# Forward transform: ordering of the per-sample scale reload on the Vector engine against earlier uses of that scale

A Trainium2 kernel in raw Bass, reviewed for correctness before it was run.

## The reference

~~~python
import numpy as np
import jax
import jax.numpy as jnp
def _softmax(x, axis=-1):
    return jax.nn.softmax(x, axis=axis)
def _gelu(x):
    return jax.nn.gelu(x, approximate=True)
def _silu(x):
    return jax.nn.silu(x)
def _sigmoid(x):
    return jax.nn.sigmoid(x)
def _layernorm(x, axis=-1, eps=1e-5):
    m = jnp.mean(x, axis=axis, keepdims=True)
    v = jnp.var(x, axis=axis, keepdims=True)
    return (x - m) / jnp.sqrt(v + eps)
def _scatter_add(tgt, idx, src, axis=0):
    return tgt.at[idx].add(src)
def _segment_sum(src, seg, n):
    return jax.ops.segment_sum(src, seg, n)
kernel_name = 'mk_conv_preact_d2_conv_nchw32_a29c12'
def setup_inputs(seed: int = 0):
    np.random.seed(seed)
    _w = jnp.asarray
    def _rec_inputs():
        import jax
        import jax.numpy as jnp
        _gk = jax.random.key(seed)
        x = -0.000125 + 0.9999 * jax.random.normal(jax.random.fold_in(_gk, 1), (16, 32, 256, 256), jnp.float32)
        return x
    x = _rec_inputs()
    def _L0_conv_setup():
        import jax, jax.numpy as jnp
        import numpy as np
        E = 4
        OUT_CH = 32
        IN_CH = 32
        KSIZE = 3
        PAD = 1
        TEMPERATURE = 30.0
        HIDDEN = IN_CH // 4
        def _dyn_conv(x, w):
            def one(xi, wi):
                return jax.lax.conv_general_dilated(xi[None], wi, window_strides=(1, 1), padding=[(PAD, PAD), (PAD, PAD)], dimension_numbers=('NCHW', 'OIHW', 'NCHW'))[0]
            return jax.vmap(one)(x, w)
        key = jax.random.key(seed)
        ks = jax.random.split(key, 6)
        x = jax.random.normal(ks[0], (16, IN_CH, 256, 256), dtype=jnp.float32)
        w_c1 = jax.random.normal(ks[1], (HIDDEN, IN_CH), dtype=jnp.float32) * (2.0 / IN_CH) ** 0.5
        w_c2 = jax.random.normal(ks[2], (E * OUT_CH, HIDDEN), dtype=jnp.float32) * (2.0 / HIDDEN) ** 0.5
        weight1 = jax.random.normal(ks[3], (E, OUT_CH, IN_CH, KSIZE, KSIZE), dtype=jnp.float32)
        weight2 = jax.random.normal(ks[4], (E, OUT_CH, OUT_CH, KSIZE, KSIZE), dtype=jnp.float32)
        weight3 = jax.random.normal(ks[5], (E, OUT_CH, OUT_CH, KSIZE, KSIZE), dtype=jnp.float32)
        return {'x': x, 'w_c1': w_c1, 'w_c2': w_c2, 'weight1': weight1, 'weight2': weight2, 'weight3': weight3}
    _L0_conv_all = _L0_conv_setup()
    _L0_conv_in = {k: v for k, v in _L0_conv_all.items() if k in ('w_c1', 'w_c2', 'weight1', 'weight2', 'weight3', )}
    del _L0_conv_all
    def _L1_conv_setup():
        import jax, jax.numpy as jnp
        import numpy as np
        MODES_H, MODES_W = (32, 32)
        IN_CH, OUT_CH = (32, 32)
        def dht2d(x, is_inverse=False):
            X = jnp.fft.fft2(x)
            h = X.real - X.imag
            if is_inverse:
                h = h / (x.shape[-2] * x.shape[-1])
            return h
        def flip_periodic(x):
            for ax in (-2, -1):
                x = jnp.roll(jnp.flip(x, axis=ax), 1, axis=ax)
            return x
        key = jax.random.key(seed)
        k1, k2, k3 = jax.random.split(key, 3)
        init_std = (2.0 / (IN_CH + OUT_CH)) ** 0.5
        x = jax.random.normal(k1, (16, IN_CH, 256, 256), dtype=jnp.float32)
        weight = init_std * jax.random.normal(k2, (IN_CH, OUT_CH, 2 * MODES_H, 2 * MODES_W), dtype=jnp.float32)
        bias = init_std * jax.random.normal(k3, (OUT_CH, 1, 1), dtype=jnp.float32)
        return {'x': x, 'weight': weight, 'bias': bias}
    _L1_conv_all = _L1_conv_setup()
    _L1_conv_in = {k: v for k, v in _L1_conv_all.items() if k in ('weight', 'bias', )}
    del _L1_conv_all
    return {
        "x": x,
        "L0_conv_w_c1": _L0_conv_in["w_c1"],
        "L0_conv_w_c2": _L0_conv_in["w_c2"],
        "L0_conv_weight1": _L0_conv_in["weight1"],
        "L0_conv_weight2": _L0_conv_in["weight2"],
        "L0_conv_weight3": _L0_conv_in["weight3"],
        "L1_conv_weight": _L1_conv_in["weight"],
        "L1_conv_bias": _L1_conv_in["bias"],
    }
def reference(x, L0_conv_w_c1, L0_conv_w_c2, L0_conv_weight1, L0_conv_weight2, L0_conv_weight3, L1_conv_weight, L1_conv_bias):
    import jax
    import jax.numpy as jnp
    def _L0_conv_ref(x, w_c1, w_c2, weight1, weight2, weight3):
        import jax, jax.numpy as jnp
        import numpy as np
        E = 4
        OUT_CH = 32
        IN_CH = 32
        KSIZE = 3
        PAD = 1
        TEMPERATURE = 30.0
        HIDDEN = IN_CH // 4
        def _dyn_conv(x, w):
            def one(xi, wi):
                return jax.lax.conv_general_dilated(xi[None], wi, window_strides=(1, 1), padding=[(PAD, PAD), (PAD, PAD)], dimension_numbers=('NCHW', 'OIHW', 'NCHW'))[0]
            return jax.vmap(one)(x, w)
        B = x.shape[0]
        gap = x.mean(axis=(2, 3))
        h = jax.nn.relu(gap @ w_c1.T)
        coeff = (h @ w_c2.T).reshape(B, OUT_CH, E)
        coeff = jax.nn.softmax(coeff / TEMPERATURE, axis=2)
        def assemble(w):
            flat = w.reshape(E, OUT_CH, -1)
            agg = jnp.einsum('boe,eoc->boc', coeff, flat)
            return agg.reshape(B, OUT_CH, *w.shape[2:])
        w1 = assemble(weight1)
        w2 = assemble(weight2)
        w3 = assemble(weight3)
        out = _dyn_conv(x, w1)
        out = _dyn_conv(out, w2)
        out = _dyn_conv(out, w3)
        return out
    def _L1_conv_ref(x, weight, bias):
        import jax, jax.numpy as jnp
        import numpy as np
        MODES_H, MODES_W = (32, 32)
        IN_CH, OUT_CH = (32, 32)
        def dht2d(x, is_inverse=False):
            X = jnp.fft.fft2(x)
            h = X.real - X.imag
            if is_inverse:
                h = h / (x.shape[-2] * x.shape[-1])
            return h
        def flip_periodic(x):
            for ax in (-2, -1):
                x = jnp.roll(jnp.flip(x, axis=ax), 1, axis=ax)
            return x
        b, c, h, w = x.shape
        X = dht2d(x)
        Xr = flip_periodic(X)
        ch, cw = (h // 2, w // 2)
        sl_h = slice(ch - MODES_H, ch + MODES_H)
        sl_w = slice(cw - MODES_W, cw + MODES_W)
        Xc = X[:, :, sl_h, sl_w]
        Xrc = Xr[:, :, sl_h, sl_w]
        kernel = weight
        kernel_rev = flip_periodic(weight)
        x_even = (Xc + Xrc) * 0.5
        x_odd = (Xc - Xrc) * 0.5
        total = jnp.einsum('bixy,ioxy->boxy', x_even, kernel) + jnp.einsum('bixy,ioxy->boxy', x_odd, kernel_rev)
        pw_l = (w - 2 * MODES_W) // 2
        pw_r = pw_l + int(w % 2 == 1)
        ph_l = (h - 2 * MODES_H) // 2
        ph_r = ph_l + int(h % 2 == 1)
        total = jnp.pad(total, ((0, 0), (0, 0), (ph_l, ph_r), (pw_l, pw_r)))
        out = dht2d(total, is_inverse=True)
        out = out + bias
        return out
    def _gn(v, G=16, eps=1e-5):
        B_, C_, H_, W_ = v.shape
        g = v.reshape(B_, G, C_ // G, H_, W_)
        m = jnp.mean(g, axis=(2, 3, 4), keepdims=True)
        s = jnp.var(g, axis=(2, 3, 4), keepdims=True)
        return ((g - m) / jnp.sqrt(s + eps)).reshape(v.shape)
    def _ln_c(v, eps=1e-6):
        m = jnp.mean(v, axis=1, keepdims=True)
        s = jnp.var(v, axis=1, keepdims=True)
        return (v - m) / jnp.sqrt(s + eps)
    def _ln_t(v, eps=1e-5):
        m = jnp.mean(v, axis=-1, keepdims=True)
        s = jnp.var(v, axis=-1, keepdims=True)
        return (v - m) / jnp.sqrt(s + eps)
    def _to_tokens(v):
        B_, C_, H_, W_ = v.shape
        return v.reshape(B_, C_, H_ * W_).transpose(0, 2, 1)
    def _from_tokens(t, like):
        B_, C_, H_, W_ = like.shape
        return t.transpose(0, 2, 1).reshape(B_, C_, H_, W_)
    x = x + _L0_conv_ref(_gn(x), L0_conv_w_c1, L0_conv_w_c2, L0_conv_weight1, L0_conv_weight2, L0_conv_weight3)
    x = x + _L1_conv_ref(_gn(x), L1_conv_weight, L1_conv_bias)
    return x
_drawn_inputs = setup_inputs
def setup_inputs(seed=0):
    import zlib
    import numpy as np
    out = dict(_drawn_inputs(seed))
    spreads = {}
    factors = {'L0_conv_w_c1': 37.102,
     'L0_conv_w_c2': 32.198,
     'L1_conv_weight': 64.0,
     'L1_conv_bias': 199.64}
    for name, (base, spread) in spreads.items():
        noise = np.random.default_rng([zlib.crc32(name.encode()), seed]).standard_normal(out[name].shape)
        drawn = base * np.exp(spread * noise) if base else spread * noise
        out[name] = jnp.asarray(drawn.astype(out[name].dtype))
    for name, factor in factors.items():
        out[name] = (out[name] * factor).astype(out[name].dtype)
    return out
~~~

## The kernel before

This version failed with a data race:

~~~text
RaceCondition: Single-core race (core 0)
WRITE(f_scale_now) without proper synchronization with prior op READ(f_scale_now) which is DVE instruction #6834, but this WRITE is only synchronized with DVE instructions through #6830.
Prior Instruction I-4074 : DVE TensorScalarPtr wait:S[f_hi_ready0]>=R[DVE_tmp_4071] out=[dt.float16@f_xl0_set:[[2048, 128], [1024, 2], [1, 512]]] in=[dt.float32@f_xt2_set:[[2048, 128], [1024, 2], [1, 512]], dt.float32@f_scale_now_set+24:[[32, 128], [1, 1]], dt.float16@f_xh0_set:[[2048, 128], [1024, 2], [1, 512]]] op0=AluOpType.mult reverse0=False op1=AluOpType.subtract reverse1=False apply_transpose=False is_tensor_scalar_addr=False is_scalar_tensor_tensor=True is_tensor_tensor_scan=False negate_second_output=False  update:S[f_lo_ready0]++1
Current Instruction I-4088 : DVE TensorCopy out=[dt.float32@f_scale_now_set:[[32, 128], [1, 32]]] in=[dt.float32@f_norm_set:R[DVE_tmp_4093][[1024, 128], [1, 32]]]  update:S[f_now_ready]++1
~~~

Parts that the change does not touch are left out, as marked.

~~~python
import numpy as np
import concourse.bass as bass
from concourse import mybir
from contextlib import ExitStack
P = 128
C = 32
IMG = 256
W2 = IMG + 2
E = 4
TAPS = 9
Q = 4
CHUNK = 2
NCH = 33
SLOTS = 3
CREDIT = 3
WSCALE = 1024.0
HALF = 2.0
TEMP = 30.0
EPS = 1e-5
MW = 3 * 64
def constants():
    c4 = np.arange(P) // 4
# ... lines 23 to 35 left out
NCONST = 5 * P + 8
def build_convs(nc, x, w_c1, w_c2, w1, w2, w3, consts, x1d, stats1_d, S):
    f32, f16 = mybir.dt.float32, mybir.dt.float16
    ALU, ACT, AX = mybir.AluOpType, mybir.ActivationFunctionType, mybir.AxisListType
    experts_d = [w1, w2, w3]
    with ExitStack() as ctx:
        sb = lambda n, s, d=f32: ctx.enter_context(nc.sbuf_tensor(n, s, d))
        ps = lambda n, s, d=f32: ctx.enter_context(nc.psum_tensor(n, s, d))
        sem = lambda n: ctx.enter_context(nc.semaphore(n))
# ... lines 45 to 105 left out
        hi_ready = [sem(f"hi{n}_ready") for n in range(3)]
        lo_ready = [sem(f"lo{n}_ready") for n in range(3)]
        bhi_ready = [sem(f"bhi{n}_ready") for n in range(3)]
        blo_ready = [sem(f"blo{n}_ready") for n in range(3)]
# ... lines 110 to 121 left out
        def _(sp):
# ... lines 123 to 163 left out
            with sp.Fori(0, S) as s:
                nxt = sp.snap((s + 1) % S)
                n0 = sp.snap(s * NCH)
                with sp.Fori(0, 3) as i:
                    ni = sp.snap(n0 + i * 6)
                    for k, buf in ((0, "A"), (1, "B")):
                        g = 1 + k
                        sp.wait_ge(x1_ready, ni + (3 * g + 1) + 1)
                        store_out(buf, s, i * 12 + (6 * g - 4))
                        sp.wait_ge(lo_ready[0], ni + (3 * g + 3) + 1)
                        load_x(buf, s, i * 12 + 6 * (g + 2), 6)
                        load_res(buf, s, i * 12 + (6 * (g + 2) - 4))
                        sp.wait_ge(stat_read, s * 8 + i * 2 + (k + 1))
                        load_stat(buf, nxt, i * 2 + (g + 1))
                for g, buf in ((7, "A"), (8, "B")):
                    sp.wait_ge(x1_ready, n0 + (3 * g + 1) + 1)
                    store_out(buf, s, 6 * g - 4)
                    sp.wait_ge(lo_ready[0], n0 + (3 * g + 3) + 1)
                    load_x(buf, s, 6 * (g + 2), 6 if g == 7 else 4)
                    load_res(buf, s, 6 * (g + 2) - 4)
# ... lines 184 to 232 left out
        def _(pe):
# ... lines 234 to 259 left out
            def conv(n, t, slot, count, first):
                pe.wait_ge(bhi_ready[n], count + (1 + CREDIT))
                pe.wait_ge(blo_ready[n], count + (1 + CREDIT))
                emptied = x1_ready if n == 2 else lo_ready[n + 1]
                pe.wait_ge(emptied, (count if first else count - 1) + 1)
                r, s0, dst = ring[n], slot * CHUNK, bank[n][t % 2]
# ... lines 266 to 357 left out
        def _(dve):
# ... lines 359 to 373 left out
            for n in range(3):
                for counter in (conv_done[n], bhi_ready[n], blo_ready[n]):
                    dve.sem_inc(counter, CREDIT)
                dve.sem_inc(lo_ready[n], 1)
                dve.sem_inc(w_ready[n], 1)
            for counter in (x1_ready, x1_stat, *stored.values()):
# ... lines 380 to 448 left out
            def b_ring(n, slot, count):
                dve.wait_ge(lo_ready[n], count + 1 + 1)
                dve.wait_ge(conv_done[n], count - 2 + CREDIT)
                copy_b(nc.vector.tensor_copy, n, "lo", slot).then_inc(blo_ready[n], 1)
            def lo(n, t, edges, count):
# ... lines 454 to 457 left out
                for b, k, sc in spans(n, edges, base):
# ... lines 459 to 462 left out
                    last = nc.vector.scalar_tensor_tensor(at("Alo"), src[:, b * IMG:(b + k) * IMG].rearrange("p (b w) -> p b w", b=k),
                                                          sc, at("Ahi"), ALU.mult, ALU.subtract)
                last.then_inc(lo_ready[n], 1)
                b_ring(n, slot, count)
            def x1(t, buf, at_block, uses, bn_slot, count):
# ... lines 468 to 552 left out
        def _(pool):
# ... lines 554 to 587 left out
            def normalise(t, buf, at_block, here, count, pb):
                if here is not None:
                    pool.wait_ge(x_here[buf], here)
                pool.wait_ge(lo_ready[0], count + 1)
                pool.wait_ge(conv_done[0], count - 2 + CREDIT)
                pool.wait_ge(bhi_ready[0], count - 1 + CREDIT)
# ... lines 594 to 597 left out
                if t == NCH - 1:
                    nc.gpsimd.memset(ring[0]["Ahi"][:, s0:s0 + CHUNK, :].rearrange("p a b -> p (a b)").bitcast(f32), 0.0).then_inc(hi_ready[0], 1)
                    nc.gpsimd.memset(ring[0]["Alo"][:, s0:s0 + CHUNK, :].rearrange("p a b -> p (a b)").bitcast(f32), 0.0).then_inc(lo_ready[0], 1)
                    return
                src = x_in[buf][:, at_block:at_block + CHUNK, :]
                nc.gpsimd.tensor_scalar(hi, src, norm_now[:, 0:1], norm_now[:, 1:2], ALU.mult, ALU.add).then_inc(hi_ready[0], 1)
                link(nc.gpsimd.tensor_scalar(xn[:], src, norm_now[:, 0:1], norm_now[:, 1:2], ALU.mult, ALU.add), pb)
                pool.wait_ge(hi_ready[0], count + 1)
                nc.gpsimd.tensor_tensor(lo, xn[:], hi, ALU.subtract).then_inc(lo_ready[0], 1)
            def start(k, count, here, pb):
                pool.wait_ge(lo_ready[0], count + 1)
                pool.sem_inc(passed, 1)
                link(nc.gpsimd.tensor_scalar(norm_now[:], norm_next[:], 1.0, None, ALU.mult), pb)
# ... lines 611 to 642 left out
M = 64
KY = 16
# ... lines 645 to 661 left out
NH = M + 1
WAVE = 256.0
XSCALE = 64.0
OFF_W, OFF_BACK = 2 * NH, 2 * NH + 4 * MW2
OFF_GROUP = OFF_BACK + 2 * IMG
OFF_PICK = OFF_GROUP + P
NSPEC = OFF_PICK + C
ROWS = 4
# ... lines 670 to 685 left out
def load_opposite(engine, w, k, wr, here):
    for g in range(2):
        y0 = 32 * g + ROWS * k
        lo, n = M - y0 - ROWS + 1, ROWS if y0 else ROWS - 1
        p = slice(g * M + C, (g + 1) * M)
        engine.dma_start(wr[p, :, 0:n], w[:, :, lo:lo + n, :].rearrange("i o t x -> i o (t x)")).then_inc(here, 16)
        if n < ROWS:
            engine.dma_start(wr[p, :, n], w[:, :, 0, :]).then_inc(here, 16)
def build_forward(nc, x1d, stats_d, spec, f_d, fm_d, w, wt, wr, S):
    f32, f16 = mybir.dt.float32, mybir.dt.float16
    ALU, ACT = mybir.AluOpType, mybir.ActivationFunctionType
    NX = 4
    with ExitStack() as ctx:
        sb = lambda n, s, d=f32: ctx.enter_context(nc.sbuf_tensor("f_" + n, s, d))
        ps = lambda n, s: ctx.enter_context(nc.psum_tensor("f_" + n, s, f32))
        sem = lambda n: ctx.enter_context(nc.semaphore("f_" + n))
        cst = sb("cst", [P, NSPEC])
        part_w = lambda cs, wc: cst[:, OFF_W + (2 * cs + wc) * MW2:OFF_W + (2 * cs + wc + 1) * MW2]
        groupq = cst[:, OFF_GROUP:OFF_GROUP + P]
        pick = cst[:, OFF_PICK:OFF_PICK + C]
        wave = sb("wave", [P, 2, 2, NH], f16)
        mv = sb("mv", [P, S, 2])
        gm = sb("gm", [P, 2, S])
        dev = sb("dev", [P, S])
        raw = sb("raw", [P, S])
        root = sb("root", [P, S])
        var = sb("var", [P, S])
        expo = sb("expo", [P, S])
        ones = sb("ones", [P, P])
        spread = sb("spread", [P, 2, S, C])
        norm = sb("norm", [P, 2, S, C])
        scale_now = sb("scale_now", [P, C])
        rsq = sb("rsq", [P, 2, S, C // 4])
        rs_now = sb("rs_now", [P, 2, C // 4])
        rs_mid = sb("rs_mid", [P, 1])
        xt = [sb(f"xt{i}", [P, 2, 4, IMG]) for i in range(NX)]
        xh = [sb(f"xh{i}", [P, 2, 4, IMG], f16) for i in range(2)]
        xl = [sb(f"xl{i}", [P, 2, 4, IMG], f16) for i in range(2)]
        y = [sb(f"y{i}", [P, 2, 2, 4, M // 2]) for i in range(2)]
        y_mid = sb("y_mid", [P, 2, C])
        fs = [sb(f"fs{i}", [P, 2, 4, P]) for i in range(2)]
        f_mid = sb("f_mid", [C, P])
        b1 = [ps(f"b1{i}", [P, 2, 512]) for i in range(2)]
        b2 = [ps(f"b2{i}", [P, 512]) for i in range(2)]
        bs = [ps(f"bs{i}", [P, 512]) for i in range(2)]
        here, pch, dch, pw, sp_ready, now_ready, prep, norm_ready, rs_ready = (
            sem(n) for n in ("here", "pch", "dch", "pw", "sp_ready", "now_ready", "prep", "norm_ready", "rs_ready"))
        x_here = [sem(f"x_here{i}") for i in range(NX)]
        hi_ready = [sem(f"hi_ready{i}") for i in range(2)]
        lo_ready = [sem(f"lo_ready{i}") for i in range(2)]
        y_ps = [sem(f"y_ps{i}") for i in range(2)]
        y_ready = [sem(f"y_ready{i}") for i in range(2)]
        f_ps = [sem(f"f_ps{i}") for i in range(2)]
        f_ready = [sem(f"f_ready{i}") for i in range(2)]
        f_out = [sem(f"f_out{i}") for i in range(2)]
        mid_ps, mid_ready, mid_out, w_here, w_turned = (
            sem(n) for n in ("mid_ps", "mid_ready", "mid_out", "w_here", "w_turned"))
        block = ctx.enter_context(nc.Block())
        xv = x1d.rearrange("s (a p) c w -> s p a c w", p=P)
        fv = f_d.rearrange("s m (g c) r n -> s (c r) m g n", c=4)
        @block.sync
        def _(sp):
            sp.dma_start(cst[:], spec).then_inc(here, 16)
            sp.dma_start(mv[:], stats_d).then_inc(here, 16)
            def load(s, g):
                sp.dma_start(xt[g % NX][:], xv[s, :, :, 4 * g:4 * g + 4, :]).then_inc(x_here[g % NX], 16)
            for g in range(NX):
                load(0, g)
            for g in range(NX, 8):
                sp.wait_ge(lo_ready[g % 2], 2 * (g // 2 - 1))
                load(0, g)
            with sp.Fori(0, S - 1) as before:
                s = sp.snap(before + 1)
                n = sp.snap(before * 8)
                for g in range(8):
                    sp.wait_ge(lo_ready[g % 2], n + (2 * (g // 2) + 6))
                    load(s, g)
            for b in range(NX):
                sp.wait_ge(x_here[b], 16 * 2 * S)
            for half in range(2):
                sp.wait_ge(f_out[half], 32 * S + 1)
            sp.wait_ge(mid_out, 16 * S + 1)
        @block.tensor
        def _(pe):
            pe.wait_ge(here, 32)
            nc.tensor.matmul(bs[0][:, 0:S], groupq, mv[:, :, 0], start=True, stop=True).then_inc(pw, 1)
            pe.wait_ge(prep, 1)
            nc.tensor.matmul(bs[1][:, 0:S], groupq, var[:], start=True, stop=True).then_inc(pw, 1)
            pe.wait_ge(sp_ready, 1)
            nc.tensor.matmul(bs[0][:, 0:S * C], ones[:], spread[:, 0].rearrange("p s c -> p (s c)"), start=True, stop=True)
            nc.tensor.matmul(bs[1][:, 0:S * C], ones[:], spread[:, 1].rearrange("p s c -> p (s c)"), start=True, stop=True).then_inc(pw, 1)
            def over_h(buf, n):
                pe.wait_ge(lo_ready[buf], n * 2 + 2)
                pe.wait_ge(y_ready[buf], n + 1)
                for c in range(4):
                    for wc in range(2):
                        dst = b1[buf][:, wc, c * NH:(c + 1) * NH]
                        cols = slice(wc * P, (wc + 1) * P)
                        for a in range(2):
                            nc.tensor.matmul(dst, xh[buf][:, a, c, cols], wave[:, 0, a], start=(a == 0), stop=False)
                            nc.tensor.matmul(dst, xh[buf][:, a, c, cols], wave[:, 1, a], start=False, stop=False)
                            last = nc.tensor.matmul(dst, xl[buf][:, a, c, cols], wave[:, 0, a], start=False, stop=(a == 1))
                last.then_inc(y_ps[buf], 1)
            def over_w(buf, n):
                pe.wait_ge(y_ready[buf], n + 2)
                pe.wait_ge(f_ready[buf], n + 1)
                for k in range(4):
                    cs, wc = k // 2, k % 2
                    last = nc.tensor.matmul(b2[buf][:, 0:MW2], y[buf][:, wc, cs].rearrange("p c k -> p (c k)"),
                                            part_w(cs, wc), start=(k == 0), stop=(k == 3))
                last.then_inc(f_ps[buf], 1)
            pe.wait_ge(norm_ready, 1)
            with pe.Fori(0, S) as s:
                with pe.Fori(0, 4) as i:
                    n = pe.snap(s * 4 + i)
                    over_h(0, n)
                    over_h(1, n)
                    over_w(0, n)
                    over_w(1, n)
                pe.wait_ge(mid_ready, s + 1)
                for wc in range(2):
                    last = nc.tensor.matmul(bs[0][0:C, 0:MW2], y_mid[:, wc, :], part_w(0, wc), start=(wc == 0), stop=(wc == 1))
                last.then_inc(mid_ps, 1)
        @block.vector
        def _(dve):
            k = [0]
            def link(ins):
                k[0] += 1
                ins.then_inc(dch, 1)
                dve.wait_ge(dch, k[0])
            for counters in (f_out, f_ps, y_ps, f_ready, y_ready, (mid_ps, mid_ready, mid_out)):
                for counter in counters:
                    dve.sem_inc(counter, 1)
            nc.vector.memset(ones[:], 1.0)
            link(nc.vector.memset(expo[:], -0.5))
            dve.wait_ge(here, 32)
            along = cst[:, 0:2 * NH].rearrange("p (a k) -> p a k", a=2)
            link(nc.vector.tensor_copy(wave[:, 0], along))
            nc.vector.tensor_tensor(wave[:, 1], along, wave[:, 0], ALU.subtract)
            dve.wait_ge(pw, 1)
            link(nc.vector.tensor_copy(gm[:, 0], bs[0][:, 0:S]))
            link(nc.vector.tensor_tensor(dev[:], mv[:, :, 0], gm[:, 0], ALU.subtract))
            link(nc.vector.tensor_tensor(dev[:], dev[:], dev[:], ALU.mult))
            nc.vector.tensor_tensor(var[:], dev[:], mv[:, :, 1], ALU.add).then_inc(prep, 1)
            dve.wait_ge(pw, 2)
            link(nc.vector.tensor_scalar(dev[:], bs[1][:, 0:S], EPS, None, ALU.add))
            link(nc.vector.tensor_tensor(raw[:], gm[:, 0], gm[:, 0], ALU.mult))
            nc.vector.tensor_tensor(raw[:], raw[:], dev[:], ALU.add).then_inc(prep, 1)
            dve.wait_ge(pch, 2)
            link(nc.vector.tensor_tensor(gm[:, 1], gm[:, 1], raw[:], ALU.mult))
            link(nc.vector.tensor_tensor(gm[:, 1], gm[:, 1], root[:], ALU.mult))
            link(nc.vector.tensor_scalar(gm[:, 1], gm[:, 1], 1.0 / (XSCALE * WAVE), None, ALU.mult))
            link(nc.vector.tensor_scalar(gm[:, 0], root[:], XSCALE, None, ALU.mult))
            bc = lambda i: gm[:, i].unsqueeze(2).to_broadcast([P, S, C])
            pb = pick.unsqueeze(1).to_broadcast([P, S, C])
            nc.vector.tensor_tensor(spread[:, 0], bc(0), pb, ALU.mult)
            nc.vector.tensor_tensor(spread[:, 1], bc(1), pb, ALU.mult).then_inc(sp_ready, 1)
            dve.wait_ge(pw, 3)
            link(nc.vector.tensor_copy(norm[:, 0].rearrange("p s c -> p (s c)"), bs[0][:, 0:S * C]))
            link(nc.vector.tensor_copy(norm[:, 1].rearrange("p s c -> p (s c)"), bs[1][:, 0:S * C]))
            for q in range(4):
                for sign in range(2):
                    pq = slice(q * C, (q + 1) * C)
                    last = nc.vector.tensor_scalar(rsq[pq, sign], norm[pq, 1].rearrange("p s (g c) -> p s g c", c=4)[:, :, :, q],
                                                   1.0 - 2 * sign, None, ALU.mult)
            last.then_inc(norm_ready, 1)
            def take_scale(s):
                nc.vector.tensor_copy(scale_now[:], norm[:, 0, bass.ds(s, 1), :].rearrange("p a c -> p (a c)")).then_inc(now_ready, 1)
                dve.wait_ge(now_ready, s + 1)
            def lo(g, j, n):
                dve.wait_ge(hi_ready[g % 2], n * 2 + (j + 1))
                part = lambda t: t[:, :, 2 * j:2 * j + 2, :].rearrange("p a c w -> p a (c w)")
                ch = 4 * g + 2 * j
                nc.vector.scalar_tensor_tensor(part(xl[g % 2]), part(xt[g % NX]), scale_now[:, ch:ch + 1], part(xh[g % 2]),
                                               ALU.mult, ALU.subtract).then_inc(lo_ready[g % 2], 1)
            def take_y(g, n, s):
                buf = g % 2
                dve.wait_ge(y_ps[buf], n + 2)
                dve.wait_ge(f_ps[buf], n + 1)
                if g == 0:
                    dve.wait_ge(mid_ps, s + 1)
                made = b1[buf][:, :, 0:4 * NH].rearrange("p x (c k) -> p x c k", c=4)
                nc.vector.tensor_copy(y_mid[:, :, 4 * g:4 * g + 4], made[:, :, :, NH - 1])
                for wc in range(2):
                    last = nc.vector.tensor_copy(y[buf][:, wc], made[:, wc, :, 0:M].rearrange("p c (t k) -> p t c k", t=2))
                last.then_inc(y_ready[buf], 1)
            def sample(s, last):
                for p in range(4):
                    n = dve.snap(s * 4 + p) if not isinstance(s, int) else s * 4 + p
                    ahead = not (last and p == 3)
                    nx, gx = n + 1, 2 * ((p + 1) % 4)
                    take_y(2 * p, n, s)
                    if ahead:
                        lo(gx, 0, nx)
                    take_y(2 * p + 1, n, s)
                    if ahead:
                        lo(gx, 1, nx)
                        lo(gx + 1, 0, nx)
                        lo(gx + 1, 1, nx)
                    if p == 2 and not last:
                        take_scale(dve.snap(s + 1))
            dve.wait_ge(norm_ready, 1)
            take_scale(0)
            for g in range(2):
                for j in range(2):
                    lo(g, j, 0)
            with dve.Fori(0, S - 1) as s:
                sample(s, False)
            sample(S - 1, True)
        @block.gpsimd
        def _(pool):
            pool.wait_ge(prep, 2)
            nc.gpsimd.tensor_tensor(gm[:, 1], dev[:], expo[:], ALU.pow).then_inc(pch, 1)
            nc.gpsimd.tensor_tensor(root[:], raw[:], expo[:], ALU.pow).then_inc(pch, 1)
            pool.wait_ge(w_here, 5 * 16)
            pool.wait_ge(pch, 2)
            turned = [0]
            def copy(dst, src):
                turned[0] += 1
                nc.gpsimd.tensor_copy(dst, src).then_inc(w_turned, 1)
                pool.wait_ge(w_turned, turned[0])
            turn_rows(copy, wt, wr)
        @block.scalar
        def _(act):
            def hi(g, n, use):
                act.wait_ge(x_here[g % NX], use * 16)
                act.wait_ge(y_ps[g % 2], n + 1)
                for j in range(2):
                    part = lambda t: t[:, :, 2 * j:2 * j + 2, :].rearrange("p a c w -> p a (c w)")
                    ch = 4 * g + 2 * j
                    nc.scalar.activation(part(xh[g % 2]), part(xt[g % NX]), ACT.Copy, scale=scale_now[:, ch:ch + 1]
                                         ).then_inc(hi_ready[g % 2], 1)
            def take_f(g, n, s):
                buf, half, k = g % 2, g // 4, g % 4
                if k == 0:
                    act.wait_ge(f_out[half], s * 32 + 1)
                act.wait_ge(f_ps[buf], n + 2)
                rs = lambda sign: rs_now[:, sign, g:g + 1]
                made = b2[buf][:, 0:MW2].rearrange("p (t n) -> p t n", t=2)
                nc.scalar.activation(fs[half][:, 0, k, :].rearrange("p (t n) -> p t n", t=2), made[:, :, 0:M], ACT.Copy, scale=rs(0))
                nc.scalar.activation(fs[half][:, 1, k, 0:M], made[:, 0, M:0:-1], ACT.Copy, scale=rs(0))
                nc.scalar.activation(fs[half][:, 1, k, M:P], made[:, 1, M:0:-1], ACT.Copy, scale=rs(1)).then_inc(f_ready[buf], 1)
            def store(half, n, s):
                for buf in range(2):
                    act.wait_ge(f_ready[buf], n + 2)
                for m in range(2):
                    act.dma_start(fv[s, :, m, 4 * half:4 * half + 4, :], fs[half][:, m]).then_inc(f_out[half], 16)
            def sample(s, last):
                snap = (lambda v: v) if isinstance(s, int) else act.snap
                nc.scalar.copy(rs_mid[:], gm[:, 1, bass.ds(s, 1)])
                nc.scalar.copy(rs_now[:].rearrange("p t g -> p t (g)"), rsq[:, :, bass.ds(s, 1), :].rearrange("p t s g -> p t (s g)")
                               ).then_inc(rs_ready, 1)
                act.wait_ge(rs_ready, s + 1)
                for p in range(4):
                    n = snap(s * 4 + p)
                    if not (last and p == 3):
                        if p == 3:
                            act.wait_ge(now_ready, s + 2)
                        for buf in range(2):
                            g = 2 * ((p + 1) % 4) + buf
                            hi(g, n + 1, s * 2 + ((p + 1) // 2 + 1))
                    for buf in range(2):
                        take_f(2 * p + buf, n, s)
                    if p % 2:
                        store(p // 2, n, s)
                act.wait_ge(mid_ps, s + 2)
                act.wait_ge(mid_out, s * 16 + 1)
                nc.scalar.activation(f_mid[:].rearrange("c (t n) -> c t n", t=2),
                                     bs[0][0:C, 0:MW2].rearrange("c (t n) -> c t n", t=2)[:, :, 0:M], ACT.Copy,
                                     scale=rs_mid[0:C]).then_inc(mid_ready, 1)
                act.wait_ge(mid_ready, s + 2)
                act.dma_start(fm_d[s], f_mid[:]).then_inc(mid_out, 16)
            for g in range(2):
                act.wait_ge(x_here[g], 16)
            load_weights(act, w, 0, wt, w_here)
            load_opposite(act, w, 0, wr, w_here)
            act.wait_ge(norm_ready, 1)
            act.wait_ge(now_ready, 1)
            for g in range(2):
                hi(g, 0, 1)
            with act.Fori(0, S - 1) as s:
                sample(s, False)
            sample(S - 1, True)
def build_mix(nc, f_d, fm_d, w, t_d, wt, wr, S):
    f32 = mybir.dt.float32
    T = ROWS
    with ExitStack() as ctx:
        sb = lambda n, s: ctx.enter_context(nc.sbuf_tensor("m_" + n, s, f32))
        ps = lambda n, s: ctx.enter_context(nc.psum_tensor("m_" + n, s, f32))
        sem = lambda n: ctx.enter_context(nc.semaphore("m_" + n))
        ft = [sb(f"ft{i}", [P, S, T, M]) for i in range(2)]
        to = [sb(f"to{i}", [P, S, M]) for i in range(2)]
        bank = [[[ps(f"bank{i}{g}{h}", [P, 512]) for h in range(2)] for g in range(2)] for i in range(2)]
        here = [sem(f"here{i}") for i in range(2)]
        wr_here, turned, emptied, passed = (sem(n) for n in ("wr_here", "turned", "emptied", "passed"))
        done = sem("done")
        packed = [sem(f"packed{g}") for g in range(2)]
        gone = [sem(f"gone{g}") for g in range(2)]
        block = ctx.enter_context(nc.Block())
        NCK = M // 2 // T
        re = lambda g: slice(g * M, g * M + C)
        im = lambda g: slice(g * M + C, (g + 1) * M)
        @block.sync
        def _(sp):
            for k in range(NCK):
                buf = k % 2
                if k == 0:
                    sp.sem_inc(here[0], 32)
                if k:
                    sp.wait_ge(turned, k)
                    load_opposite(sp, w, k, wr, wr_here)
                if k >= 2:
                    sp.wait_ge(done, k - 1)
                for g in range(2):
                    y0 = 32 * g + T * k
                    for part, p in ((0, re(g)), (1, im(g))):
                        for t in range(T):
                            sp.dma_start(ft[buf][p, :, t, :], mode_rows(f_d, fm_d, y0 + t, slice(part * M, (part + 1) * M)).rearrange("b i n -> i b n")
                                         ).then_inc(here[buf], 16)
                if k:
                    load_weights(sp, w, k, wt[buf], here[buf])
            for g in range(2):
                sp.wait_ge(gone[g], 16 * NCK)
        @block.tensor
        def _(pe):
            def chunk(buf, n):
                for kx in range(M):
                    half, col = kx // 32, (kx % 32) * S
                    for t in range(T):
                        for g in range(2):
                            pg = slice(g * M, (g + 1) * M)
                            last = nc.tensor.matmul(bank[buf][g][half][t * C:(t + 1) * C, col:col + S], wt[buf][pg, :, t, kx],
                                                    ft[buf][pg, :, t, kx], start=True, stop=True)
                last.then_inc(done, 1)
            with pe.Fori(1, NCK // 2 + 1) as k2:
                for buf in range(2):
                    pe.wait_ge(here[buf], k2 * (18 * 16))
                    pe.wait_ge(turned, k2 * 2 + (buf - 1))
                    pe.wait_ge(emptied, k2 * 2 + (buf - 1))
                    pe.sem_inc(passed, 1)
                    chunk(buf, k2)
        @block.vector
        def _(dve):
            dve.sem_inc(emptied, 2)
            dve.sem_inc(turned, 1)
            def turn(k):
                dve.wait_ge(wr_here, 16 * (2 * k))
                if k >= 2:
                    dve.wait_ge(done, k - 1)
                turn_rows(nc.vector.tensor_copy, wt[k % 2], wr).then_inc(turned, 1)
            def pack(k):
                for g in range(2):
                    dve.wait_ge(done, k + 1)
                    if k:
                        dve.wait_ge(gone[g], 16 * k)
                    for half in range(2):
                        last = nc.vector.tensor_copy(to[g][:, :, 32 * half:32 * half + 32],
                                                     bank[k % 2][g][half][:, 0:32 * S].rearrange("p (x b) -> p b x", b=S))
                    last.then_inc(packed[g] if g == 0 else emptied, 1)
            for k in range(NCK):
                if k + 1 < NCK:
                    turn(k + 1)
                pack(k)
        @block.scalar
        def _(act):
            for k in range(NCK):
                for g in range(2):
                    y0 = 32 * g + k * T
                    if g == 0:
                        act.wait_ge(packed[0], k + 1)
                    else:
                        act.wait_ge(emptied, k + 3)
                    act.dma_start(t_d[:, y0:y0 + T].rearrange("b t o x -> (t o) b x"), to[g][:]).then_inc(gone[g], 16)
def build_inverse(nc, t_d, x1d, bias, spec, out_d, S):
    f32 = mybir.dt.float32
    ALU = mybir.AluOpType
    NB = 4
    with ExitStack() as ctx:
        sb = lambda n, s: ctx.enter_context(nc.sbuf_tensor("i_" + n, s, f32))
        ps = lambda n, s: ctx.enter_context(nc.psum_tensor("i_" + n, s, f32))
        sem = lambda n: ctx.enter_context(nc.semaphore("i_" + n))
        back = sb("back", [P, 2 * IMG])
        back_h, back_w = back[:, 0:IMG], back[:, IMG:2 * IMG]
        bias_bc = sb("bias_bc", [P, C])
        t2 = [sb(f"t2{i}", [P, 16, P]) for i in range(2)]
        tt = sb("tt", [P, 16, M])
        u = [sb(f"u{i}", [P, IMG]) for i in range(2)]
        xt = [sb(f"xt{i}", [P, 2, 4, IMG]) for i in range(NB)]
        ot = [sb(f"ot{i}", [P, 2, 4, IMG]) for i in range(NB)]
        ub = [ps(f"ub{i}", [P, 512]) for i in range(2)]
        ob = [ps(f"ob{i}", [P, 512]) for i in range(4)]
        here, zeroed, u_ps, u_ready, o_ps, o_ready = (sem(n) for n in ("here", "zeroed", "u_ps", "u_ready", "o_ps", "o_ready"))
        t_here = sem("t_here")
        t2_ready = [sem(f"t2_ready{i}") for i in range(2)]
        x_here = [sem(f"x_here{i}") for i in range(NB)]
        gone = [sem(f"gone{i}") for i in range(NB)]
        block = ctx.enter_context(nc.Block())
        xv = x1d.rearrange("s (a p) c w -> s p a c w", p=P)
        ov = out_d.rearrange("s c (a p) w -> s a p c w", p=P)
        @block.sync
        def _(sp):
# ... lines 1087 to 1177 left out
def build(nc, x, w_c1, w_c2, weight1, weight2, weight3, mode_w, bias, consts, spec, out):
    f32, S = mybir.dt.float32, x.shape[0]
    scratch = lambda name, shape: nc.dram_tensor(name, shape, f32, kind="Internal").ap()
# ... lines 1181 to 1185 left out
    with ExitStack() as ctx:
        weights = lambda name: ctx.enter_context(nc.sbuf_tensor(name, [P, C, ROWS, M], f32))
# ... lines 1188 to 1191 left out
_INS = ["x", "L0_conv_w_c1", "L0_conv_w_c2", "L0_conv_weight1", "L0_conv_weight2", "L0_conv_weight3",
        "L1_conv_weight", "L1_conv_bias"]
def kernel(**inputs):
# ... lines 1195 to 1200 left out
    args = [nc.dram_tensor(n, a.shape, mybir.dt.from_np(a.dtype), kind="ExternalInput").ap() for n, a in arrays.items()]
    out = nc.dram_tensor("out", inputs["x"].shape, mybir.dt.float32, kind="ExternalOutput").ap()
# ... lines 1203 to 1206 left out
~~~

## The change

The forward transform keeps one sample's per-channel scales in `scale_now`, which the Scalar engine uses for the fp16 high part and the Vector engine for the fp16 remainder. The Vector engine reloads this buffer for the next sample at `p == 2`, once the last two channel groups of the current sample have been split. The change makes it wait for the completion counters of both remainder buffers before the reload, so every read of the old scales has finished. The rest of the pipeline keeps its schedule.

~~~diff
--- before.py
+++ after.py
@@ -882,8 +882,10 @@
                         lo(gx, 1, nx)
                         lo(gx + 1, 0, nx)
                         lo(gx + 1, 1, nx)
                     if p == 2 and not last:
+                        for buf in range(2):
+                            dve.wait_ge(lo_ready[buf], s * 8 + 8)
                         take_scale(dve.snap(s + 1))
             dve.wait_ge(norm_ready, 1)
             take_scale(0)
             for g in range(2):
~~~

## The check

The check is the build for the chip, then a run in the instruction-level simulator with its race detector on. The run must end, and the outputs must be finite and agree with the reference within bounds. The ways it can end:

A. it passes
B. a data race: two accesses to the same memory (SBUF, PSUM or DRAM) that nothing orders, a PSUM bank conflict among them
C. a semaphore race: a wait that different increments can meet, or an increment or clear that is not ordered with a wait and can change what the wait sees
D. deadlock or hang: instructions wait on each other for ever, whether the build finds the cycle, the simulator stops, or the run times out
E. NaN or inf turns up in an output or on the way
F. wrong values: finite, but they differ from the reference by more than the check allows
G. a read of memory that was never written or still holds another tile's data, or an access out of bounds
H. the build refuses the kernel: no space, an operand or instruction that the hardware rules do not allow, or a check of the builder such as low-precision accumulation
I. the chip stops the program with an error

## The review, before the run

**The reported pair.** The prior read is at `f_scale_now_set+24` with output `xl0`, which is `lo(6, 0, 3)` in sample 0. The write is the copy in `take_scale`. Program order on one engine is not completion; the Trainium skill's "VectorE: DVE Perf Modes" page says the drain between two Vector instructions does not make a read after a write safe, though the pair here is a write after a read. A wait on the readers' own counter is the right kind of edge.

**Value of the new wait.** `lo_ready` is not in the pre-increment list, so it starts at 0.
- Its only producer is `lo`, one increment per `(g, j)`, two per buffer per step `n`.
- The prologue's four calls give 2 on each buffer.
- In sample `s`, after p=0 each buffer stands at 8s+4, after p=1 at 8s+6, and after p=2 at 8s+8.
- The wait asks for `s * 8 + 8`, exactly what has been issued. A smaller number would leave `lo(6,1)` or `lo(7,1)` open; a larger one would hang.
- Both buffers are waited on, so all four last readers are covered.
- The producer is one in-order engine, so no other increment can meet the wait.

**Scalar engine reads of `scale_now`.** `hi` for n=4s+3 brings each `hi_ready` to 8s+8. The `lo` calls at p=2 wait for that through `n * 2 + (j + 1)` on both buffers, before the reload. The next `hi` that needs new scales waits `now_ready >= s + 2`, which `take_scale(s+1)` supplies. Vector's own later reads follow the wait inside `take_scale`.

**Last trip.** `not last` skips the block for S-1. The loop reloads at most index S-1. `s * 8 + 8` on a loop variable has the same form as `s * 32 + 1` on the Scalar engine.

**Code the earlier run may not have reached**
- `xt`: for later samples the load waits `n + (2 * (g // 2) + 6)`. For g=0 of sample 1 this is 6, so `lo(4)` is done. For g=2 it is 8, so `lo(6)` is done. Each `lo` follows its `hi`, so both readers are covered.
- `x_here`: uses are 2s+1 for g=2,3, 2s+2 for g=4..7, and 2s+3 for the next sample's g=0,1. These match two loads per buffer per sample.
- `xh`, `xl`: `hi(n)` waits `y_ps >= n+1`, which means `over_h(n-1)` is done. That step itself waited for `lo(n-1)`.
- `b1`, `y`, `b2`: the pre-increment of 1 makes each wait name the previous use. PSUM is 4+2+2 = 8 banks, and every reader is ordered against the matmul that reuses its bank.
- `y_mid`: `take_y(0, …)` waits `mid_ps >= s+1`. The middle matmul follows `over_w(1, 4s+3)`, which waited for the last `take_y`.
- `bs[0]`: the middle matmul waits `mid_ready >= s+1`, so the previous read is finished.
- `rs_mid`, `rs_now`: the next sample's copies follow `act.wait_ge(mid_ready, s + 2)`, after every activation that read them.
- `fs`: two stores of 16 per half per sample match `s * 32 + 1`. `f_mid` matches `s * 16 + 1`. The final waits total 32S+1 and 16S+1.

**Deadlock.** The added waits need only Vector instructions already issued. Those need `hi(4s+3)`, which the Scalar engine issues at p=2 before it waits on `now_ready` at p=3. No cycle is added.

**Mixing stage.** Sixteen `ft` loads plus two weight loads match `18 * 16`, with 32 added once for chunk 0. `turned`, `emptied`, `done` and `gone` agree with their waits. Matmuls into one bank use disjoint columns or quadrants and nothing accumulates.

**Numerics.** The new lines only wait. The remainder uses the same scale as its high part, and rms cancels in the final factor.

**Least trusted.** The inverse stage and helpers such as `turn_rows` and `mode_rows` are not shown, and the earlier run stopped in the first sample, so later ordering and final values rest on reading alone. One such place is `scale=rs_mid[0:C]`, which needs the channel order of `gm` on the first 32 partitions. The factor is close to constant for near-zero means, so the effect would be small.

Chances: A 80%, B 7%, C 2%, D 2%, E 1%, F 5%, G 1%, H 1%, I 1%.

Forecast: A

## The result

The version passed the check. It also gave the right result on a Trainium2 chip.

## Why

**What the earlier run decides.** The version without the two waits failed on one pair: the read of `f_scale_now_set+24` by a Vector instruction, then the Vector copy that rewrites all 32 columns. With output `xl0`, input `xt2` and channel 24 = `4 * g + 2 * j`, the reader is `lo` with g=6, j=0. Both are Vector instructions in program order, and the checker did not take that as an ordering. The only lines added are the waits, and the check then passes, so the waits closed the reported pair.

**Why the old order ended at #6830.** By code order, the reader is preceded by the three copies of `take_y(4, …)`, and before those by `lo(5, 1, …)`. If the numbering counts these instructions alone, #6830 is that `lo`. It is also where the old chain ends: `lo` waits `hi_ready`, the Scalar engine's `hi` waits `act.wait_ge(y_ps[g % 2], n + 1)`, and that matmul group waited `pe.wait_ge(lo_ready[buf], n * 2 + 2)` for the previous step. The numbering is inferred, but it fits.

**The value of the wait.** `lo_ready` is not pre-incremented, and each step adds two per buffer. The prologue gives 2. In sample `s`, the steps at p=0, 1 and 2 bring each buffer to 8s+4, 8s+6 and 8s+8. `dve.wait_ge(lo_ready[buf], s * 8 + 8)` asks for exactly what has been issued.
- With 8s+7, the second `lo` of that buffer would not be named by that wait.
- With 8s+9, Vector would wait for the p=3 `lo`, which stands after the wait in its own stream, and it would hang.
- With only `lo_ready[0]`, nothing would name `lo(7, 0)` and `lo(7, 1)`, which are issued last.

None of these was run. Nor was `lo_ready[1]` alone, which might be enough because `lo(7, 1)` is the last reader in program order.

**The other readers of `scale_now`.** The Scalar engine's old reads end with `hi` for n=4s+3. The `lo` calls wait for it through `dve.wait_ge(hi_ready[g % 2], n * 2 + (j + 1))`, which reaches 8s+8 on both buffers before the reload. Its next read follows `act.wait_ge(now_ready, s + 2)` at p=3, and `take_scale(s+1)` raises that counter to s+2. Vector's own new reads follow `dve.wait_ge(now_ready, s + 1)` inside `take_scale`.

**No cycle.** In code order, the Scalar engine issues `hi` for n=4s+3 at p=2 and waits on `now_ready` at p=3. The new Vector wait stands between them in the dependency chain and, of these two, needs the former alone.

**Neighbouring reuse.**
- `xt`: with `n` eight times the old sample's index, the load for g=0 of the next sample waits for n+6 and g=2 for n+8, so the last `lo` on that tile has finished, and each `lo` follows its `hi`.
- `xh`: `hi` waits `y_ps >= n+1`, which is the previous matmul group because the counter starts at 1.
- PSUM: `b1` takes four banks, `b2` two and `bs` two, eight in all, and each reuse from one step or sample to the next waits on its reader's counter.
- `rs_mid` and `rs_now`: the next copies follow `act.wait_ge(mid_ready, s + 2)`.

**Numbers.** The new lines only wait. High part and remainder still use the same scale, since no reader of the old scale can overlap the reload.

**Not settled.** The earlier run ended at its first report, so it says nothing about later stages; the pass and the chip run cover those. The left-out helpers and the body of the inverse stage are known here only through those two runs. The report does not print which trip of the sample loop it caught.

## On a chip

In general a simulator pass leaves real engine and DMA timing untested; here one run on a Trainium2 chip also gave the right result. The Trainium skill's "VectorE: DVE Perf Modes" page reports measured stale reads for a same-engine read after a write with no semaphore, but nothing shown measures this write after a read, so whether the old version would have gone wrong on a chip is not known.

## The review in hindsight

The forecast was right. The deciding step was the count: "after p=0 each buffer stands at 8s+4, after p=1 at 8s+6, and after p=2 at 8s+8", set against `s * 8 + 8`. It shows in one move that the two waits name every Vector reader issued so far and ask for none that comes later. The second useful step was to cover the Scalar engine's reads through `hi_ready`, so the reload is ordered against both engines, and then to check that `hi` for n=4s+3 is issued before the `now_ready` wait.

One step is stated without its argument. The review places the reported reader "in sample 0" and says "the earlier run stopped in the first sample". The report gives a register for both the wait value and the source offset, and nothing was counted to tie #6834 to a trip. The reader's identity as g=6, j=0 follows from `+24`, `xl0` and `xt2`. The trip needs a further step: the old chain leaves the same pair unordered on the first trip too, so a checker that stops at its first report would be expected to stop there.

The place it trusted least, the parts not shown and `rs_mid[0:C]`, gave no trouble under the check.

## What to carry to other kernels

When a buffer is reloaded by the same engine that reads it, program order did not satisfy the race detector here; a wait on the counters that the last readers increment closed the report. When such a wait is added, tabulate the counter from its start through every call before the wait, and, where that engine's own readers are the counter's sole producers, compare the wait with the value already issued: less leaves a reader unnamed by that wait, more makes the engine wait for its own later instruction. Then check every other engine that reads the buffer, for both the end of the old reads and the start of the new ones.
